# Rework of the GNN kernel's closing chunks: split gather, split pick helpers, row-wise scatter on the PE array, reordered closing layers

A Trainium2 kernel in raw Bass, reviewed for correctness before it was run.

## The reference

~~~python
import numpy as np
import jax
import jax.numpy as jnp
def _softmax(x, axis=-1):
    return jax.nn.softmax(x, axis=axis)
def _gelu(x):
    return jax.nn.gelu(x, approximate=True)
def _silu(x):
    return jax.nn.silu(x)
def _sigmoid(x):
    return jax.nn.sigmoid(x)
def _layernorm(x, axis=-1, eps=1e-05):
    m = jnp.mean(x, axis=axis, keepdims=True)
    v = jnp.var(x, axis=axis, keepdims=True)
    return (x - m) / jnp.sqrt(v + eps)
def _scatter_add(tgt, idx, src, axis=0):
    return tgt.at[idx].add(src)
def _segment_sum(src, seg, n):
    return jax.ops.segment_sum(src, seg, n)
kernel_name = 'mk_gnn_preln_d1_gnn_r8_fca230'
def setup_inputs(seed: int=0):
    np.random.seed(seed)
    _w = jnp.asarray
    def _rec_inputs():
        import jax
        import jax.numpy as jnp
        _gk = jax.random.key(seed)
        x = -0.000202 + 1 * jax.random.normal(jax.random.fold_in(_gk, 1), (6250, 64), jnp.float32)
        _s = jax.random.randint(jax.random.fold_in(_gk, 2), (100000,), 0, 6250, jnp.int32)
        _d = jax.random.randint(jax.random.fold_in(_gk, 3), (100000,), 0, 6250, jnp.int32)
        _loop = jnp.arange(6250, dtype=jnp.int32)
        src = jnp.concatenate([_s, _d, _loop])
        dst = jnp.concatenate([_d, _s, _loop])
        _o = jnp.argsort(dst, stable=True)
        src = src[_o]
        dst = dst[_o]
        edge_attr_64 = -5.16925e-05 + 1.00005 * jax.random.normal(jax.random.fold_in(_gk, 11), (206250, 64), jnp.float32)
        return (x, src, dst, edge_attr_64)
    x, src, dst, edge_attr_64 = _rec_inputs()
    def _L0_gnn_setup():
        import jax, jax.numpy as jnp
        import numpy as np
        N_NODES = 12500
        N_EDGES = 200000
        D = 64
        key = jax.random.key(seed)
        ks = jax.random.split(key, 7)
        x = jax.random.normal(ks[0], (N_NODES, D), dtype=jnp.float32)
        edge_index = jax.random.randint(ks[1], (2, N_EDGES), 0, N_NODES, dtype=jnp.int64)
        edge_attr = jax.random.normal(ks[2], (N_EDGES, D), dtype=jnp.float32)
        s = 1.0 / np.sqrt(D)
        W1 = jax.random.normal(ks[3], (D, D), dtype=jnp.float32) * s
        b1 = jnp.zeros((D,), dtype=jnp.float32)
        W2 = jax.random.normal(ks[4], (D, D), dtype=jnp.float32) * s
        b2 = jnp.zeros((D,), dtype=jnp.float32)
        return {'x': x, 'edge_index': edge_index, 'edge_attr': edge_attr, 'W1': W1, 'b1': b1, 'W2': W2, 'b2': b2}
    _L0_gnn_all = _L0_gnn_setup()
    _L0_gnn_in = {k: v for k, v in _L0_gnn_all.items() if k in ('W1', 'b1', 'W2', 'b2')}
    del _L0_gnn_all
    return {'x': x, 'src': src, 'dst': dst, 'edge_attr_64': edge_attr_64, 'L0_gnn_W1': _L0_gnn_in['W1'], 'L0_gnn_b1': _L0_gnn_in['b1'], 'L0_gnn_W2': _L0_gnn_in['W2'], 'L0_gnn_b2': _L0_gnn_in['b2']}
def reference(x, src, dst, edge_attr_64, L0_gnn_W1, L0_gnn_b1, L0_gnn_W2, L0_gnn_b2):
    import jax
    import jax.numpy as jnp
    def _L0_gnn_ref(x, edge_index, edge_attr, W1, b1, W2, b2):
        import jax, jax.numpy as jnp
        import numpy as np
        N_NODES = 12500
        N_EDGES = 200000
        D = 64
        src = edge_index[0]
        dst = edge_index[1]
        msg = jax.nn.relu(x[src] + edge_attr)
        agg = jax.ops.segment_sum(msg, dst, num_segments=x.shape[0])
        h = x + agg
        h = jax.nn.relu(h @ W1 + b1)
        return h @ W2 + b2
    edge_index = jnp.stack([src, dst])
    h = jnp.maximum(_layernorm(x, axis=-1), 0.0)
    x = x + _L0_gnn_ref(h, edge_index, edge_attr_64, L0_gnn_W1, L0_gnn_b1, L0_gnn_W2, L0_gnn_b2)
    return x
_drawn_inputs = setup_inputs
def setup_inputs(seed=0):
    import zlib
    import numpy as np
    out = dict(_drawn_inputs(seed))
    spreads = {'L0_gnn_b1': (0.0, 0.8), 'L0_gnn_b2': (0.0, 0.8)}
    factors = {}
    for name, (base, spread) in spreads.items():
        noise = np.random.default_rng([zlib.crc32(name.encode()), seed]).standard_normal(out[name].shape)
        drawn = base * np.exp(spread * noise) if base else spread * noise
        out[name] = jnp.asarray(drawn.astype(out[name].dtype))
    for name, factor in factors.items():
        out[name] = (out[name] * factor).astype(out[name].dtype)
    return out
~~~

## The kernel before

This version passed the check below.

Parts that the change does not touch are left out, as marked.

~~~python
from contextlib import ExitStack
import numpy as np
import concourse.bass as bass
from concourse import mybir
from concourse.alu_op_type import AluOpType as ALU
ACT = mybir.ActivationFunctionType
F32 = mybir.dt.float32
I32 = mybir.dt.int32
AX_X = mybir.AxisListType.X
P = 128
D = 64
EPS = 1e-5
N_NODES = 6250
N_EDGES = 206250
NODES_PER_PART = -(-N_NODES // P)
NODES_PAD = NODES_PER_PART * P
GROUP = 7
N_GROUPS = NODES_PER_PART // GROUP
assert N_GROUPS * GROUP == NODES_PER_PART
TILES_PER_CHUNK = 13
CHUNK = TILES_PER_CHUNK * P
N_CHUNKS = -(-N_EDGES // CHUNK)
EDGES_PAD = N_CHUNKS * CHUNK
SLOTS = 4
PAIR = 2
PAIRS = SLOTS // PAIR
TURNS = N_CHUNKS // SLOTS
assert TURNS * SLOTS == N_CHUNKS
MARGIN = 8
WIN = 64
AGG_COLS = MARGIN + NODES_PAD + WIN
BLOCK = 64
ENDS = 2
SEGMENT_STEPS = 3
N_BLOCKS = NODES_PAD // BLOCK
BANK = 512
TURN_ROWS = (4, GROUP - 4)
TURNS_BESIDE = ((0, 1, 2, 3), (4, 5), (6,), ())
FIRST_HALF = 4
NEAR_CHUNKS, FAR_CHUNKS = slice(0, 3 * SLOTS), slice(3 * SLOTS, N_CHUNKS)
PART = 192
FIRST_PART_TURN = 2
LOOP_PARTS = TURNS - FIRST_PART_TURN
LOOP_NODES = LOOP_PARTS * PART
LAST_NODES = 6048
END_PARTS = ((LOOP_NODES, LAST_NODES), (LAST_NODES, NODES_PAD))
END_COLS = NODES_PAD - LOOP_NODES
PENULT, LAST = LOOP_PARTS, LOOP_PARTS + 1
N_PARTS = LOOP_PARTS + len(END_PARTS)
LAST_CHUNK = -(-LAST_NODES * N_EDGES // (N_NODES * CHUNK)) + 1
assert LOOP_NODES < LAST_NODES and N_CHUNKS - SLOTS < LAST_CHUNK < N_CHUNKS
WEIGHT_LOADS = 6
PE_TILES = (4, 4, 4, 4)
PE_FIRST = (4, 4, 4, 4)
PE_MAX = max(PE_TILES)
PE_TURN = sum(PE_TILES)
CHUNKS_FREE = 2
CANDS_FREE = CHUNKS_FREE * PE_TILES[0]
assert PE_FIRST[-1] == PE_TILES[-1] and PE_MAX >= max(PE_FIRST)
CAND = GROUP
ROW_SLOT = 3
ROW_CHUNKS = [(t, ROW_SLOT) for t in (8, 15, 22, 29)]
ROWS_AT = 11
ROWS_A_LOAD = 4
KEY_BLOCKS = N_GROUPS
KEYS_BEHIND = 1
POOL_LOW = 3
WARM_ROWS = (P, P - 1, P // 2)
FIRST_NEAR = 1
NEAR_GROUPS = sum(len(g) for g in TURNS_BESIDE[:FIRST_NEAR + 1])
CAND_BANKS = 4
F16 = mybir.dt.float16
BF16 = mybir.dt.bfloat16
SCALE = 2048.0
assert D ** 0.5 * SCALE < 65504
ROUND = 1.5 * 2.0 ** 23
def pe_tiles(t, u):
    return PE_FIRST[u] if t == 0 else PE_TILES[u]
def row_tiles(t, u):
    return int((t, u) in ROW_CHUNKS)
def pool_tiles(t, u):
    return TILES_PER_CHUNK - pe_tiles(t, u) - row_tiles(t, u)
def pe_before(t, u, i=0):
    return sum(pe_tiles(c // SLOTS, c % SLOTS) for c in range(t * SLOTS + u)) + i
def pool_through(t, u):
    return sum(pool_tiles(k, u) for k in range(t + 1))
def rows_through(t, u):
    return P * (ROW_CHUNKS.index((t, u)) + 1)
def cand_bank(t, u, i):
    return pe_before(t, u, i) % CAND_BANKS
def bank_uses_before(t, u, i):
# ... lines 92 to 100 left out
def build(nc, x_rows, x_t, src_t, src_rows, src_keys, src_cands, dst_t, base_t, edges_t, w1, b1, w2, b2, out):
    h_table = nc.dram_tensor("h_table", [NODES_PAD, D], F32, kind="Internal").ap()
    h_store = h_table.rearrange("(a p b) d -> p a (b d)", a=N_GROUPS, p=P)
    key_table = nc.dram_tensor("key_table", [P, P * PE_MAX], F16, kind="Internal").ap()
    with ExitStack() as ctx:
        def sb(name, shape, dt=F32):
            return ctx.enter_context(nc.sbuf_tensor(name, shape, dt))
        def sem(name):
            return ctx.enter_context(nc.semaphore(name))
# ... lines 110 to 152 left out
        idx_all = sb("idx_all", [P, N_CHUNKS, TILES_PER_CHUNK], I32)
        idx_again = sb("idx_again", [P, TILES_PER_CHUNK], I32)
        edge_pair = [sb(f"edge_pair{h}", [P, PAIR, TILES_PER_CHUNK, D]) for h in range(PAIRS)]
        edge = [edge_pair[u // PAIR][:, u % PAIR, :, :] for u in range(SLOTS)]
        gath_wide = [sb(f"gath{u}", [P, TILES_PER_CHUNK + (u == ROW_SLOT), D]) for u in range(SLOTS)]
        gath = [gath_wide[u][:, 0:TILES_PER_CHUNK, :] for u in range(SLOTS)]
        row_idx = sb("row_idx", [len(ROW_CHUNKS), P], I32)
        parts = sb("parts", [P, ENDS, D, TILES_PER_CHUNK])
        msg = parts[:, 0, :, :].rearrange("p d r -> p (d r)").rearrange("p (r d) -> p r d", d=D)
        ends = [sb(f"ends{u}", [P, ENDS, D]) for u in range(SLOTS)]
        onehot = [sb(f"onehot{u}", [P, ENDS, WIN]) for u in range(SLOTS)]
        src_k = sb("src_k", [P, P * PE_MAX], I32)
        key_h = sb("key_h", [P, P * PE_MAX], F16)
        row_pick = sb("row_pick", [P, PAIR, P], F16)
        src_c = sb("src_c", [P, N_CHUNKS, PE_MAX], I32)
        warm = sb("warm", [P, len(WARM_ROWS), D])
        cand_mask = sb("cand_mask", [P, N_CHUNKS * PE_MAX, CAND])
        key_iota_i = sb("key_iota_i", [P, KEY_BLOCKS], I32)
        key_iota = sb("key_iota", [P, KEY_BLOCKS])
# ... lines 172 to 195 left out
        ps_edge = ctx.enter_context(nc.psum_tensor("ps_edge", [P, 2 * BANK], F32))
        ps = [ctx.enter_context(nc.psum_tensor(f"ps{i}", [P, BANK], F32)) for i in range(2)] + \
            [ps_edge[:, i * BANK:(i + 1) * BANK] for i in range(2)]
        edge_near = ps_edge[:, 0:TILES_PER_CHUNK * D].rearrange("p (r d) -> p r d", d=D)
        ps_cand = [ctx.enter_context(nc.psum_tensor(f"ps_cand{i}", [P, BANK], F32)) for i in range(CAND_BANKS)]
# ... lines 201 to 236 left out
        cands_ready = sem("cands_ready")
        masked = sem("masked")
        selected = sem("selected")
        first_idx_loaded = sem("first_idx_loaded")
        late_idx_loaded = sem("late_idx_loaded")
        row_idx_loaded = sem("row_idx_loaded")
        rows_landed = sem("rows_landed")
        edge_loaded = [sem(f"edge_loaded{h}") for h in range(PAIRS)]
        gathered = [sem(f"gathered{u}") for u in range(SLOTS)]
        slot_taken = sem("slot_taken")
        summed = sem("summed")
        edge_copied = sem("edge_copied")
        parted = sem("parted")
        ends_ready = sem("ends_ready")
        key_bias_made = sem("key_bias_made")
        key_distances = sem("key_distances")
        act_hots = sem("act_hots")
        scattered = sem("scattered")
        accumulated = sem("accumulated")
# ... lines 256 to 277 left out
        again_stored = sem("again_stored")
        def slot_rows(t, u):
            shift = int(u == ROW_SLOT and not row_tiles(t, u))
            return gath_wide[u][:, shift:shift + TILES_PER_CHUNK, :]
        def gather_rows(rows, idx, tiles, signal, released=None):
            for r in range(tiles):
                if released is not None and r in released:
                    nc.gpsimd.wait_ge(cands_ready, released[r])
                nc.gpsimd.indirect_dma_start(
                    out=rows[:, r, :], out_offset=None, in_=h_table,
                    in_offset=bass.IndirectOffsetOnAxis(ap=idx[:, r:r + 1], axis=0),
                ).then_inc(signal, 16)
        def first(t):
            return isinstance(t, int) and t == 0
        def back(t, u, n):
# ... lines 293 to 343 left out
        def _(sp):
# ... lines 345 to 415 left out
            with sp.If(flag > 0):
                with sp.Fori(0, N_CHUNKS) as c:
                    sp.wait_ge(g_free, c + 1)
                    sp.dma_start(idx_again[:, :].rearrange("p (c r) -> p c r", c=1), src_t[:, bass.ds(c, 1), :]
                                 ).then_inc(g_idx_loaded, 16)
                    sp.dma_start(edge_pair[0][:, 0:1, :, :], edges_t[:, bass.ds(c, 1), :, :]).then_inc(g_edge_loaded, 16)
                sp.wait_ge(out_stored, 16 * LAST)
                with sp.Fori(0, LOOP_PARTS) as k:
                    sp.dma_start(part_x[:, :], x_t[:, bass.ds(k * PART, PART)]).then_inc(again_loaded, 16)
                    sp.wait_ge(again_out, k + 1)
                    sp.sem_inc(store_begun, 1)
                    sp.dma_start(out[:, bass.ds(k * PART, PART)], part_out[:, :]).then_inc(again_stored, 16)
                    sp.wait_ge(again_stored, k * 16 + 16)
                    sp.sem_inc(store_begun, 1)
# ... lines 430 to 434 left out
        def _(pool):
# ... lines 436 to 447 left out
            nc.gpsimd.tensor_scalar(quot_k[0], src_k[:, :], 1.0 / CAND, -(CAND // 2) / CAND, ALU.mult,
                                    ALU.add).then_inc(key_step, 1)
            pool.wait_ge(key_step, 1)
            nc.gpsimd.tensor_scalar(quot_k[1], quot_k[0], ROUND, None, ALU.add).then_inc(key_step, 1)
            pool.wait_ge(key_step, 2)
            nc.gpsimd.tensor_scalar(key_h[:, :], quot_k[1], -ROUND, None, ALU.add).then_inc(keys_made, 1)
            pool.wait_ge(iota_made, 3)
            for i, n in enumerate(WARM_ROWS):
                nc.gpsimd.indirect_dma_start(
                    out=warm[0:n, i, :], out_offset=None, in_=x_rows.rearrange("p a b d -> (p a b) d"),
                    in_offset=bass.IndirectOffsetOnAxis(ap=iota_p[0:n, 0:1], axis=0),
                ).then_inc(warmed, 16)
            pool.wait_ge(first_idx_loaded, 16)
            pool.wait_ge(h_stored, 16 * N_GROUPS)
            def gather_chunk(t, u):
                if (t, u) == (1, 0):
                    pool.wait_ge(late_idx_loaded, 16)
                pool.wait_ge(summed, t * SLOTS + (u + 1))
                n, m, k = pool_tiles(t, u), pe_tiles(t, u), row_tiles(t, u)
                gather_rows(slot_rows(t, u)[:, k:, :], idx_all[:, t * SLOTS + u, k:], n, gathered[u],
                            {i * n // m: pe_before(t, u, i) + 1 for i in range(m)})
            pool.sem_inc(summed, SLOTS)
            pool.sem_inc(cands_ready, CANDS_FREE)
            for t in range(TURNS):
                for u in range(SLOTS):
                    gather_chunk(t, u)
            pool.wait_ge(warmed, 16 * len(WARM_ROWS))
            pool.wait_ge(flag_ready, 1)
            flag = pool.value_load(outside_i[0:1, 0:1], min_val=0, max_val=P)
            with pool.If(flag > 0):
# ... lines 478 to 483 left out
        def _(act):
# ... lines 485 to 539 left out
            def key_differences(t, u):
                n = pe_tiles(t, u) * P
                if u % PAIR == 0 or first(t):
                    act.wait_ge(key_loaded[u // PAIR], t * 16 + 16)
                if u >= 2 or not first(t):
                    act.wait_ge(cands_ready, pe_before(*back(t, u, 1)) + CANDS_FREE)
                for a in range(KEY_BLOCKS):
                    last = nc.scalar.activation(keyhot[u % 2][:, a, 0:n], key[u][:, P * PE_MAX - n:], ACT.Abs,
                                                bias=key_bias[:, a:a + 1])
                last.then_inc(key_distances, 1)
            def key_hots(t, u):
                n = pe_tiles(t, u) * P
# ... lines 552 to 554 left out
            def compare_keys(t, u):
                key_differences(t, u)
                key_hots(t, u)
            def copy_next(t, u):
                act.wait_ge(parted, t * SLOTS + u)
                copy_edges(t, u)
            act.sem_inc(act_hots, 1)
# ... lines 562 to 575 left out
            act.wait_ge(weights_loaded, 16 * WEIGHT_LOADS)
            for t in range(FIRST_PART_TURN, TURNS):
                for u in range(SLOTS):
                    if u == SLOTS - 1:
                        act.wait_ge(layer1_done, t - (FIRST_PART_TURN - 1))
                        first_relu(part_z1[:, :], part_bank[0], z1_ready)
                    copy_next(*back(t, u, 2))
                    compare_keys(t, u)
            copy_next(TURNS - 1, SLOTS - 2)
            copy_next(TURNS - 1, SLOTS - 1)
            act.wait_ge(layer1_done, PENULT + 1)
            first_relu(end_z1[:, end_cols(PENULT)], end_bank(PENULT, 0), z1_ready)
            act.wait_ge(flag_ready, 1)
            flag = act.value_load(outside_i[0:1, 0:1], min_val=0, max_val=P)
            with act.If(flag > 0):
                with act.Fori(0, N_CHUNKS) as c:
                    act.wait_ge(g_summed, c + 1)
                    nc.scalar.activation(msg, edge_sum, ACT.Relu).then_inc(g_msg, 1)
                with act.Fori(0, LOOP_PARTS) as k:
                    act.wait_ge(again_layer1, k + 1)
                    first_relu(part_z1[:, :], part_bank[0], again_z1)
                act.wait_ge(again_layer1, PENULT + 1)
                first_relu(end_z1[:, end_cols(PENULT)], end_bank(PENULT, 0), again_z1)
            act.wait_ge(layer1_done, LAST + 1)
            first_relu(end_z1[:, end_cols(LAST)], end_bank(LAST, 0), z1_ready)
        @block.vector
        def _(dve):
# ... lines 603 to 611 left out
            nc.vector.tensor_copy(key_iota[:, :], key_iota_i[:, :])
            nc.vector.tensor_scalar(key_bias[:, :], key_iota_i[:, :], -1.0, None, ALU.mult).then_inc(key_bias_made, 1)
            nc.vector.tensor_copy(iota_pf[:, :], iota_p[:, :])
            then(nc.vector.tensor_copy(iota_f[:, :], iota_i[:, :]))
            nc.vector.tensor_scalar(ident[:, :], iota_f[:, :], iota_pf[:, 0:1], None,
                                    ALU.is_equal).then_inc(ident_made, 1)
            for u in range(PAIR):
                last = nc.vector.tensor_scalar(row_pick[:, u, :], iota_pf[:, 0:1].to_broadcast([P, P]), float(u), None,
                                               ALU.is_equal)
            last.then_inc(row_picked, 1)
            def quotient(out, steps_of, n):
                then(nc.vector.tensor_scalar(steps_of[0], n, 1.0 / CAND, -(CAND // 2) / CAND, ALU.mult, ALU.add))
                then(nc.vector.tensor_scalar(steps_of[1], steps_of[0], ROUND, None, ALU.add))
                return nc.vector.tensor_scalar(out, steps_of[1], -ROUND, None, ALU.add)
            def compare_first_keys():
                dve.wait_ge(key_loaded[0], 16)
                for a in range(KEY_BLOCKS):
                    last = nc.vector.tensor_scalar(keyhot[0][:, a, :], key[0], key_iota[:, a:a + 1], 1.0 / SCALE,
                                                   ALU.is_equal, ALU.mult)
                last.then_inc(keyhot_ready, 1)
            for g in range(N_GROUPS):
                dve.wait_ge(x_loaded[g], 16)
# ... lines 634 to 667 left out
            def candidate_masks(t):
                n = SLOTS * PE_MAX
                return nc.vector.tensor_tensor(cand_mask[:, bass.ds(t * n, n), :],
                                               cand[:, bass.ds(t * SLOTS, SLOTS), :].rearrange("p c r -> p (c r)").unsqueeze(2)
                                               .to_broadcast([P, n, CAND]),
                                               iota_f[:, 0:CAND].unsqueeze(1).to_broadcast([P, n, CAND]),
                                               ALU.is_equal).then_inc(masks_made, 1)
            def candidate_numbers():
                then(nc.vector.tensor_copy(src_cf[:, :, :], src_c[:, :, :]))
# ... lines 677 to 695 left out
            def outside_edges():
# ... lines 697 to 705 left out
                                                    in1=low[:, :], op0=ALU.is_lt, op1=ALU.max))
                then(nc.vector.scalar_tensor_tensor(out=outside_0[:, :], in0=place_max[:, :], scalar=float(WIN),
                                                    in1=apart[:, :], op0=ALU.is_ge, op1=ALU.max))
                then(nc.vector.scalar_tensor_tensor(out=outside_1[:, :], in0=least_room[:, :],
                                                    scalar=0.0, in1=outside_0[:, :],
                                                    op0=ALU.is_lt, op1=ALU.max))
                nc.vector.scalar_tensor_tensor(out=outside[:, :], in0=last_base[:, :],
                                               scalar=float(LAST_NODES + MARGIN), in1=outside_1[:, :],
                                               op0=ALU.is_lt, op1=ALU.max).then_inc(outside_ready, 1)
            def combine(t, u, between=None, ready=None):
                c = t * SLOTS + u
                if u > 0 or not first(t):
                    dve.wait_ge(selected, pe_before(t, u))
                if u == 0:
                    dve.wait_ge(masks_made, t + 1)
                for i in range(pe_tiles(t, u)):
                    buf = cand_bank(t, u, i)
                    mask = cand_mask[:, bass.ds(c * PE_MAX + (PE_MAX - pe_tiles(t, u) + i), 1), :]
                    dve.wait_ge(cands_ready, pe_before(t, u, i) + (1 + CANDS_FREE))
                    nc.vector.tensor_tensor(picked[i][:, :, :],
                                            ps_cand[buf][:, 0:D * CAND].rearrange("p (d b) -> p d b", b=CAND),
                                            mask.to_broadcast([P, D, CAND]), ALU.mult).then_inc(masked, 1)
                    if ready is not None:
                        segment_step(i, *ready)
                    dve.wait_ge(masked, pe_before(t, u, i) + 1)
                    nc.vector.tensor_reduce(slot_rows(t, u)[:, TILES_PER_CHUNK - pe_tiles(t, u) + i, :], picked[i][:, :, :], AX_X,
                                            ALU.add).then_inc(selected, 1)
                if between is not None:
                    dve.wait_ge(layer2_done, between - (FIRST_PART_TURN - 1))
                    dve.wait_ge(part_loaded, between * 16 - 16 * (FIRST_PART_TURN - 1))
                    add_residual(part_out[:, :], part_x[:, :], part_bank[1], out_ready)
                if ready is not None:
                    for step in range(pe_tiles(t, u), SEGMENT_STEPS):
                        segment_step(step, *ready)
                if u % 2 and not first(t):
                    dve.wait_ge(scattered, c - SLOTS + 1)
                nc.vector.tensor_tensor(onehot[u][:, :, :], iota_f[:, 0:WIN].unsqueeze(1).to_broadcast([P, ENDS, WIN]),
                                        place[:, bass.ds(c, 1), :].rearrange("p c k -> p (c k)").unsqueeze(2)
                                        .to_broadcast([P, ENDS, WIN]),
                                        ALU.is_equal)
            def sum_edges(t, u):
                if near(t, u):
                    dve.wait_ge(edge_copied, t * SLOTS + u)
                else:
                    dve.wait_ge(edge_loaded[u // PAIR], t * 16 + 16)
                dve.wait_ge(gathered[u], 16 * pool_through(t, u))
                if row_tiles(t, u):
                    dve.wait_ge(rows_landed, 16 * rows_through(t, u))
                if alone(t, u):
                    dve.wait_ge(selected, pe_before(t, u, pe_tiles(t, u)))
                nc.vector.tensor_tensor(edge_near if near(t, u) else edge_sum, slot_rows(t, u),
                                        edge_near if near(t, u) else edge[u], ALU.add).then_inc(summed, 1)
            def part_edges(t, u):
                dve.wait_ge(summed, t * SLOTS + (u + 1 + SLOTS))
                for k in range(ENDS):
                    last = nc.vector.scalar_tensor_tensor(
                        out=parts[:, k, :, :], in0=(edge_near if near(t, u) else edge_sum).rearrange("p r d -> p d r"),
                        scalar=0.0,
                        in1=side[:, bass.ds(t * SLOTS + u, 1), k, :].rearrange("p c r -> p (c r)").unsqueeze(1)
                        .to_broadcast([P, D, TILES_PER_CHUNK]), op0=ALU.max, op1=ALU.mult)
                last.then_inc(parted, 1)
            def add_parts(t, u):
                dve.wait_ge(parted, t * SLOTS + u + 1)
                nc.vector.tensor_reduce(ends[u][:, :, :], parts[:, :, :, :], AX_X, ALU.add).then_inc(ends_ready, 1)
            def segment_step(step, t, u):
                if step == 0:
                    sum_edges(t, u)
                elif step == 1:
                    part_edges(t, u)
                elif step == 2:
                    add_parts(t, u)
            def window_base(t, u):
                return dve.value_load(base_i[0:1, bass.ds(t * SLOTS + u, 1)], min_val=0, max_val=N_NODES - 1)
            def accumulate(t, u, base=None, scattered_through=0, behind=False):
                if base is None:
                    base = window_base(t, u)
                dve.wait_ge(scattered, t * SLOTS + (u + 1 + scattered_through))
                if u % PAIR == 0 or not behind:
                    dve.wait_ge(accumulated, t * SLOTS + u + 1)
                window = bass.ds(base + MARGIN, WIN)
                nc.vector.tensor_tensor(agg[:, window], agg[:, window],
                                        scatter_window(t, u), ALU.add).then_inc(accumulated, 1)
            def chunk(t, u, since=2, between=None, late=(6, 5)):
                if u == 0:
                    candidate_masks(t)
# ... lines 791 to 806 left out
            dve.wait_ge(turned_copied, N_GROUPS * len(TURN_ROWS))
            nc.vector.memset(agg[0:D, MARGIN + NODES_PAD:], 0.0).then_inc(accumulated, 1)
            for u in range(SLOTS):
                chunk(1, u, late=(5,) if u == 1 else (6, 5))
# ... lines 811 to 814 left out
            covered_edges()
            least_covered()
            outside_edges()
            dve.wait_ge(weights_loaded, 16 * WEIGHT_LOADS)
            base_before = window_base(TURNS - 2, SLOTS - 1)
            bases = [window_base(TURNS - 1, u) for u in range(SLOTS)]
            for t in range(FIRST_PART_TURN, TURNS):
                for u in range(SLOTS):
                    chunk(t, u, between=t if u == SLOTS - 1 else None)
            combine(TURNS - 1, SLOTS - 1, None, (TURNS - 1, SLOTS - 2))
            accumulate(TURNS - 2, SLOTS - 1, base_before, 1)
            accumulate(TURNS - 1, 0, bases[0])
            for step in range(SEGMENT_STEPS):
                if step == SEGMENT_STEPS - 1:
                    dve.wait_ge(outside_counted, 1)
                    nc.vector.tensor_copy(outside_i[0:1, 0:1], ps_cand[3][0:1, BANK - 1:BANK]).then_inc(flag_ready, 1)
                segment_step(step, TURNS - 1, SLOTS - 1)
            accumulate(TURNS - 1, 1, bases[1], 1)
            accumulate(TURNS - 1, 2, bases[2])
            accumulate(TURNS - 1, 3, bases[3])
            dve.wait_ge(accumulated, 1 + N_CHUNKS)
            dve.wait_ge(layer2_done, PENULT + 1)
            add_residual(end_out[:, end_cols(PENULT)], end_x[:, end_cols(PENULT)], end_bank(PENULT, 1), out_ready)
            dve.wait_ge(flag_ready, 1)
            flag = dve.value_load(outside_i[0:1, 0:1], min_val=0, max_val=P)
            with dve.If(flag > 0):
                dve.wait_ge(out_stored, 16 * LAST)
                nc.vector.tensor_scalar(offset[:, :, :], place[:, :, :], 0.0, None, ALU.is_ge).then_inc(g_step, 1)
                dve.wait_ge(g_step, 1)
                nc.vector.scalar_tensor_tensor(out=offset[:, :, :], in0=place[:, :, :], scalar=float(WIN),
                                               in1=offset[:, :, :], op0=ALU.is_lt, op1=ALU.mult).then_inc(g_step, 1)
                dve.wait_ge(g_step, 2)
                for k, seen in enumerate((stray, stray_lo)):
                    nc.vector.tensor_tensor(seen[:, :, :], side[:, :, k, :], offset[:, :, k].unsqueeze(2)
                                            .to_broadcast([P, N_CHUNKS, TILES_PER_CHUNK]), ALU.mult).then_inc(g_step, 1)
                dve.wait_ge(g_step, 4)
                nc.vector.tensor_tensor(stray_lo[:, :, :], stray[:, :, :], stray_lo[:, :, :], ALU.max).then_inc(g_step, 1)
                dve.wait_ge(g_step, 5)
                nc.vector.scalar_tensor_tensor(out=stray_lo[:, :, :], in0=dst_i[:, :, :], scalar=1.0,
                                               in1=stray_lo[:, :, :], op0=ALU.add, op1=ALU.mult).then_inc(g_step, 1)
                dve.wait_ge(g_step, 6)
                nc.vector.tensor_tensor(stray[:, :, :], dst_i[:, :, :], stray_lo[:, :, :], ALU.subtract).then_inc(g_step, 1)
                dve.wait_ge(g_step, 7)
                nc.vector.memset(stray_lo[:, 0, 0:1], 0.0).then_inc(g_free, 1)
                with dve.Fori(0, N_CHUNKS) as c:
                    nc.vector.tensor_copy(stray_rel[:, :],
                                          stray[:, bass.ds(c, 1), :].rearrange("p c r -> p (c r)")).then_inc(g_step, 1)
                    dve.wait_ge(g_edge_loaded, c * 16 + 16)
                    dve.wait_ge(g_gathered, c * (16 * TILES_PER_CHUNK) + 16 * TILES_PER_CHUNK)
                    nc.vector.tensor_tensor(edge_sum, gath[0][:, :, :], edge[0],
                                            ALU.add).then_inc(g_summed, 1)
                    dve.wait_ge(g_msg, c + 1)
                    nc.vector.memset(stray_lo[:, 0, 0:1], 0.0).then_inc(g_free, 1)
                    with dve.Fori(0, N_BLOCKS) as b:
                        done = c * N_BLOCKS + b
                        dve.wait_ge(g_step, done + c + 8)
                        nc.vector.tensor_tensor(stray_hot, iota_grid(BLOCK),
                                                stray_rel[:, :].unsqueeze(2).to_broadcast([P, TILES_PER_CHUNK, BLOCK]),
                                                ALU.is_equal).then_inc(g_onehot, 1)
                        dve.wait_ge(g_onehot, done + 1)
                        nc.vector.tensor_scalar(stray_rel[:, :], stray_rel[:, :], -float(BLOCK), None,
                                                ALU.add).then_inc(g_step, 1)
                        dve.wait_ge(g_scattered, done + 1)
                        block = bass.ds(b * BLOCK + MARGIN, BLOCK)
                        nc.vector.tensor_tensor(agg[:, block], agg[:, block], ps[0][:, 0:BLOCK], ALU.add).then_inc(g_accumulated, 1)
                        dve.wait_ge(g_accumulated, done + 1)
                with dve.Fori(0, LOOP_PARTS) as k:
                    dve.wait_ge(again_layer2, k + 1)
                    dve.wait_ge(again_loaded, k * 16 + 16)
                    add_residual(part_out[:, :], part_x[:, :], part_bank[1], again_out)
                dve.wait_ge(again_layer2, PENULT + 1)
                add_residual(end_out[:, end_cols(PENULT)], end_x[:, end_cols(PENULT)], end_bank(PENULT, 1), again_out)
            dve.wait_ge(layer2_done, LAST + 1)
            add_residual(end_out[:, end_cols(LAST)], end_x[:, end_cols(LAST)], end_bank(LAST, 1), out_ready)
        @block.tensor
        def _(pe):
            def turn_h(g):
                pe.wait_ge(ident_made, 1)
                pe.wait_ge(h_ready, g + 1)
                for k, n in enumerate(TURN_ROWS):
                    if g >= 2:
                        pe.wait_ge(turned_copied, (g - 2) * len(TURN_ROWS) + k + 1)
                    for i in range(n):
                        last = nc.tensor.transpose(ps[turn_bank(g, k)][0:D, i * P:(i + 1) * P],
                                                   h_a[:, g * GROUP + sum(TURN_ROWS[:k]) + i, :], ident[:, :])
                    last.then_inc(turned, 1)
            def first_candidates():
                pe.wait_ge(keyhot_ready, 1)
                for a in range(KEY_BLOCKS):
                    pe.wait_ge(table_made, a + 1)
                    for i in range(pe_tiles(0, 0)):
# ... lines 906 to 911 left out
                        if a == KEY_BLOCKS - 1:
                            last.then_inc(cands_ready, 1)
            def candidates(t, u):
                c = t * SLOTS + u
                pe.wait_ge(act_hots, c + 1)
                for i in range(pe_tiles(t, u)):
                    bank = ps_cand[cand_bank(t, u, i)]
                    uses = bank_uses_before(t, u, i)
                    if uses is not None:
                        pe.wait_ge(masked, uses)
                    for a in range(KEY_BLOCKS):
                        for half in (table_hi, table_lo):
                            last = nc.tensor.matmul(bank[:, 0:D * CAND], keyhot[u % 2][:, a, i * P:(i + 1) * P],
                                                    half[:, a, :, :].rearrange("p d b -> p (d b)"),
                                                    start=(a == 0 and half is table_hi),
                                                    stop=(a == KEY_BLOCKS - 1 and half is table_lo))
                    last.then_inc(cands_ready, 1)
            def scatter_chunk(t, u):
                c = t * SLOTS + u
                if u % PAIR and not alone(t, u):
                    pe.wait_ge(accumulated, c + 1)
                pe.wait_ge(ends_ready, c + 1)
                scatter_ends(u, scatter_window(t, u), scattered)
            for g in TURNS_BESIDE[0][:2]:
                turn_h(g)
            pe.wait_ge(row_picked, 1)
            pe.wait_ge(keys_made, 1)
            for u in range(PAIR):
                nc.tensor.matmul(ps_cand[CAND_BANKS - 1 - u][:, 0:P * PE_MAX], row_pick[:, u, :], key_h[:, :],
# ... lines 941 to 946 left out
                for g in TURNS_BESIDE[u]:
                    turn_h(g)
            pe.wait_ge(turned_copied, N_GROUPS * len(TURN_ROWS))
            scatter_chunk(0, 0)
            def pair(t, u, layer):
                candidates(t, u)
                if layer and u >= PAIR:
                    pe.wait_ge(z1_ready, t - (FIRST_PART_TURN - 1))
                    second_layer(part_z1[:, :], part_bank[1], layer2_done)
                candidates(t, u + 1)
                scatter_chunk(*back(t, u, 3))
                scatter_chunk(*back(t, u, 2))
                if layer and u < PAIR:
                    first_layer(t * PART - FIRST_PART_TURN * PART, PART, part_bank[0], layer1_done)
            for u in range(0, SLOTS, PAIR):
                pair(1, u, False)
            pe.wait_ge(weights_loaded, 16 * WEIGHT_LOADS)
            for t in range(FIRST_PART_TURN, TURNS):
                for u in range(0, SLOTS, PAIR):
                    pair(t, u, True)
            scatter_chunk(TURNS - 1, 1)
            scatter_chunk(TURNS - 1, 2)
            pe.wait_ge(outside_ready, 1)
            pe.wait_ge(masked, pe_before(TURNS, 0))
            nc.tensor.matmul(ps_cand[3][0:1, BANK - 1:BANK], outside[:, :], ones_col[:, :], start=True,
                             stop=True).then_inc(outside_counted, 1)
            pe.wait_ge(accumulated, 1 + LAST_CHUNK)
            first_end_layer(PENULT, layer1_done)
            pe.wait_ge(out_ready, LOOP_PARTS)
            scatter_chunk(TURNS - 1, 3)
            pe.wait_ge(z1_ready, PENULT + 1)
            second_layer(end_z1[:, end_cols(PENULT)], end_bank(PENULT, 1), layer2_done)
            pe.wait_ge(flag_ready, 1)
            flag = pe.value_load(outside_i[0:1, 0:1], min_val=0, max_val=P)
            pe.wait_ge(accumulated, 1 + N_CHUNKS)
            with pe.If(flag > 0):
                with pe.Fori(0, N_CHUNKS) as c:
                    pe.wait_ge(g_msg, c + 1)
                    pe.sem_inc(g_begun, 1)
                    with pe.Fori(0, N_BLOCKS) as b:
                        pe.wait_ge(g_onehot, c * N_BLOCKS + b + 1)
# ... lines 988 to 996 left out
                first_end_layer(PENULT, again_layer1)
                pe.wait_ge(again_z1, PENULT + 1)
                second_layer(end_z1[:, end_cols(PENULT)], end_bank(PENULT, 1), again_layer2)
            first_end_layer(LAST, layer1_done)
            pe.wait_ge(z1_ready, LAST + 1)
            second_layer(end_z1[:, end_cols(LAST)], end_bank(LAST, 1), layer2_done)
def kernel(x, src, dst, edge_attr_64, L0_gnn_W1, L0_gnn_b1, L0_gnn_W2, L0_gnn_b2):
    from concourse import bacc
    from concourse.bass_utils import run_bass_kernel_spmd
    x = np.asarray(x)
    x_pad = np.zeros((NODES_PAD, D), x.dtype)
    x_pad[:N_NODES] = x
    extra = EDGES_PAD - N_EDGES
    src = np.concatenate([np.asarray(src), np.zeros(extra, np.int32)])
    src_pe = src.reshape(N_CHUNKS, P, TILES_PER_CHUNK)[:, :, -PE_MAX:].transpose(0, 2, 1)
    src_keys = np.zeros((P, PE_MAX * P), np.int32)
    src_keys[:N_CHUNKS] = src_pe.reshape(N_CHUNKS, PE_MAX * P)
    src_rows = np.stack([src.reshape(N_CHUNKS, P, TILES_PER_CHUNK)[t * SLOTS + u, :, 0] for t, u in ROW_CHUNKS])
    dst = np.concatenate([np.asarray(dst), np.asarray(dst)[N_EDGES - 1:].repeat(extra)])
    edges = np.full((EDGES_PAD, D), -1e30, np.float32)
    edges[:N_EDGES] = np.asarray(edge_attr_64)
    arrays = {
        "x_rows": x_pad.reshape(N_GROUPS, P, GROUP, D).transpose(1, 0, 2, 3),
        "x_t": x_pad.T,
# ... lines 1021 to 1034 left out
    args = [nc.dram_tensor(name, a.shape, mybir.dt.from_np(a.dtype), kind="ExternalInput").ap()
            for name, a in arrays.items()]
    args.append(nc.dram_tensor("out", [D, NODES_PAD], F32, kind="ExternalOutput").ap())
# ... lines 1038 to 1041 left out
~~~

## The change

The change shortens the serial tail after the last turn. The last chunk takes its PE-selected rows first, gathers its remaining rows in an early part of six and a late part of three, and sums and multiplies each part as it lands. For the last two chunks the reduction over rows moves from a VectorE reduce to accumulating matmuls that read the products directly. The penultimate output part's two layers run earlier, between the picks, and `combine` is broken into helpers so that the tail can interleave them.

~~~diff
--- before.py
+++ after.py
@@ -53,8 +53,10 @@
 PE_TILES = (4, 4, 4, 4)
 PE_FIRST = (4, 4, 4, 4)
 PE_MAX = max(PE_TILES)
 PE_TURN = sum(PE_TILES)
+END_LATE = 3
+END_EARLY = TILES_PER_CHUNK - END_LATE
 CHUNKS_FREE = 2
 CANDS_FREE = CHUNKS_FREE * PE_TILES[0]
 assert PE_FIRST[-1] == PE_TILES[-1] and PE_MAX >= max(PE_FIRST)
 CAND = GROUP
@@ -158,8 +160,9 @@
         gath = [gath_wide[u][:, 0:TILES_PER_CHUNK, :] for u in range(SLOTS)]
         row_idx = sb("row_idx", [len(ROW_CHUNKS), P], I32)
         parts = sb("parts", [P, ENDS, D, TILES_PER_CHUNK])
         msg = parts[:, 0, :, :].rearrange("p d r -> p (d r)").rearrange("p (r d) -> p r d", d=D)
+        rows_of = parts.rearrange("p k d r -> p k (d r)").rearrange("p k (r d) -> p k r d", d=D)
         ends = [sb(f"ends{u}", [P, ENDS, D]) for u in range(SLOTS)]
         onehot = [sb(f"onehot{u}", [P, ENDS, WIN]) for u in range(SLOTS)]
         src_k = sb("src_k", [P, P * PE_MAX], I32)
         key_h = sb("key_h", [P, P * PE_MAX], F16)
@@ -242,8 +245,9 @@
         row_idx_loaded = sem("row_idx_loaded")
         rows_landed = sem("rows_landed")
         edge_loaded = [sem(f"edge_loaded{h}") for h in range(PAIRS)]
         gathered = [sem(f"gathered{u}") for u in range(SLOTS)]
+        gathered_late = sem("gathered_late")
         slot_taken = sem("slot_taken")
         summed = sem("summed")
         edge_copied = sem("edge_copied")
         parted = sem("parted")
@@ -463,10 +467,17 @@
                 if (t, u) == (1, 0):
                     pool.wait_ge(late_idx_loaded, 16)
                 pool.wait_ge(summed, t * SLOTS + (u + 1))
                 n, m, k = pool_tiles(t, u), pe_tiles(t, u), row_tiles(t, u)
-                gather_rows(slot_rows(t, u)[:, k:, :], idx_all[:, t * SLOTS + u, k:], n, gathered[u],
-                            {i * n // m: pe_before(t, u, i) + 1 for i in range(m)})
+                released = {i * n // m: pe_before(t, u, i) + 1 for i in range(m)}
+                if not alone(t, u):
+                    gather_rows(slot_rows(t, u)[:, k:, :], idx_all[:, t * SLOTS + u, k:], n, gathered[u], released)
+                    return
+                early = n - END_LATE
+                gather_rows(slot_rows(t, u)[:, m:, :], idx_all[:, t * SLOTS + u, m:], early, gathered[u],
+                            {r: count for r, count in released.items() if r < early})
+                gather_rows(slot_rows(t, u)[:, END_EARLY:, :], idx_all[:, t * SLOTS + u, END_EARLY:], END_LATE, gathered_late,
+                            {r - early: count for r, count in released.items() if r >= early})
             pool.sem_inc(summed, SLOTS)
             pool.sem_inc(cands_ready, CANDS_FREE)
             for t in range(TURNS):
                 for u in range(SLOTS):
@@ -581,11 +592,11 @@
                         first_relu(part_z1[:, :], part_bank[0], z1_ready)
                     copy_next(*back(t, u, 2))
                     compare_keys(t, u)
             copy_next(TURNS - 1, SLOTS - 2)
-            copy_next(TURNS - 1, SLOTS - 1)
             act.wait_ge(layer1_done, PENULT + 1)
             first_relu(end_z1[:, end_cols(PENULT)], end_bank(PENULT, 0), z1_ready)
+            copy_next(TURNS - 1, SLOTS - 1)
             act.wait_ge(flag_ready, 1)
             flag = act.value_load(outside_i[0:1, 0:1], min_val=0, max_val=P)
             with act.If(flag > 0):
                 with act.Fori(0, N_CHUNKS) as c:
@@ -711,49 +722,55 @@
                                                     op0=ALU.is_lt, op1=ALU.max))
                 nc.vector.scalar_tensor_tensor(out=outside[:, :], in0=last_base[:, :],
                                                scalar=float(LAST_NODES + MARGIN), in1=outside_1[:, :],
                                                op0=ALU.is_lt, op1=ALU.max).then_inc(outside_ready, 1)
-            def combine(t, u, between=None, ready=None):
-                c = t * SLOTS + u
+            def begin_picks(t, u):
                 if u > 0 or not first(t):
                     dve.wait_ge(selected, pe_before(t, u))
                 if u == 0:
                     dve.wait_ge(masks_made, t + 1)
+            def mask_candidates(t, u, i):
+                c = t * SLOTS + u
+                mask = cand_mask[:, bass.ds(c * PE_MAX + (PE_MAX - pe_tiles(t, u) + i), 1), :]
+                dve.wait_ge(cands_ready, pe_before(t, u, i) + (1 + CANDS_FREE))
+                nc.vector.tensor_tensor(picked[i][:, :, :],
+                                        ps_cand[cand_bank(t, u, i)][:, 0:D * CAND].rearrange("p (d b) -> p d b", b=CAND),
+                                        mask.to_broadcast([P, D, CAND]), ALU.mult).then_inc(masked, 1)
+            def add_candidates(t, u, i):
+                column = i if alone(t, u) else pool_tiles(t, u) + i
+                dve.wait_ge(masked, pe_before(t, u, i) + 1)
+                nc.vector.tensor_reduce(slot_rows(t, u)[:, column, :], picked[i][:, :, :], AX_X, ALU.add).then_inc(selected, 1)
+            def window_onehot(t, u):
+                c = t * SLOTS + u
+                if u % 2 and not first(t):
+                    dve.wait_ge(scattered, c - SLOTS + 1)
+                nc.vector.tensor_tensor(onehot[u][:, :, :], iota_f[:, 0:WIN].unsqueeze(1).to_broadcast([P, ENDS, WIN]),
+                                        place[:, bass.ds(c, 1), :].rearrange("p c k -> p (c k)").unsqueeze(2)
+                                        .to_broadcast([P, ENDS, WIN]),
+                                        ALU.is_equal)
+            def combine(t, u, between=None, ready=None):
+                begin_picks(t, u)
                 for i in range(pe_tiles(t, u)):
-                    buf = cand_bank(t, u, i)
-                    mask = cand_mask[:, bass.ds(c * PE_MAX + (PE_MAX - pe_tiles(t, u) + i), 1), :]
-                    dve.wait_ge(cands_ready, pe_before(t, u, i) + (1 + CANDS_FREE))
-                    nc.vector.tensor_tensor(picked[i][:, :, :],
-                                            ps_cand[buf][:, 0:D * CAND].rearrange("p (d b) -> p d b", b=CAND),
-                                            mask.to_broadcast([P, D, CAND]), ALU.mult).then_inc(masked, 1)
+                    mask_candidates(t, u, i)
                     if ready is not None:
                         segment_step(i, *ready)
-                    dve.wait_ge(masked, pe_before(t, u, i) + 1)
-                    nc.vector.tensor_reduce(slot_rows(t, u)[:, TILES_PER_CHUNK - pe_tiles(t, u) + i, :], picked[i][:, :, :], AX_X,
-                                            ALU.add).then_inc(selected, 1)
+                    add_candidates(t, u, i)
                 if between is not None:
                     dve.wait_ge(layer2_done, between - (FIRST_PART_TURN - 1))
                     dve.wait_ge(part_loaded, between * 16 - 16 * (FIRST_PART_TURN - 1))
                     add_residual(part_out[:, :], part_x[:, :], part_bank[1], out_ready)
                 if ready is not None:
                     for step in range(pe_tiles(t, u), SEGMENT_STEPS):
                         segment_step(step, *ready)
-                if u % 2 and not first(t):
-                    dve.wait_ge(scattered, c - SLOTS + 1)
-                nc.vector.tensor_tensor(onehot[u][:, :, :], iota_f[:, 0:WIN].unsqueeze(1).to_broadcast([P, ENDS, WIN]),
-                                        place[:, bass.ds(c, 1), :].rearrange("p c k -> p (c k)").unsqueeze(2)
-                                        .to_broadcast([P, ENDS, WIN]),
-                                        ALU.is_equal)
+                window_onehot(t, u)
             def sum_edges(t, u):
                 if near(t, u):
                     dve.wait_ge(edge_copied, t * SLOTS + u)
                 else:
                     dve.wait_ge(edge_loaded[u // PAIR], t * 16 + 16)
                 dve.wait_ge(gathered[u], 16 * pool_through(t, u))
                 if row_tiles(t, u):
                     dve.wait_ge(rows_landed, 16 * rows_through(t, u))
-                if alone(t, u):
-                    dve.wait_ge(selected, pe_before(t, u, pe_tiles(t, u)))
                 nc.vector.tensor_tensor(edge_near if near(t, u) else edge_sum, slot_rows(t, u),
                                         edge_near if near(t, u) else edge[u], ALU.add).then_inc(summed, 1)
             def part_edges(t, u):
                 dve.wait_ge(summed, t * SLOTS + (u + 1 + SLOTS))
@@ -773,8 +790,32 @@
                 elif step == 1:
                     part_edges(t, u)
                 elif step == 2:
                     add_parts(t, u)
+            def end_columns(part):
+                return slice(0, END_EARLY) if part == 0 else slice(END_EARLY, TILES_PER_CHUNK)
+            def end_sum(part):
+                u, cols = SLOTS - 1, end_columns(part)
+                if part == 0:
+                    dve.wait_ge(edge_copied, N_CHUNKS - 1)
+                    dve.wait_ge(selected, pe_before(TURNS, 0))
+                    dve.wait_ge(gathered[u], 16 * (pool_through(TURNS - 1, u) - END_LATE))
+                else:
+                    dve.wait_ge(gathered_late, 16 * END_LATE)
+                nc.vector.tensor_tensor(edge_near[:, cols, :], slot_rows(TURNS - 1, u)[:, cols, :], edge_near[:, cols, :], ALU.add
+                                        ).then_inc(summed, 1)
+            def end_products(c, cols, summed_through):
+                dve.wait_ge(summed, summed_through)
+                if c == N_CHUNKS - 1:
+                    dve.wait_ge(scattered, c)
+                else:
+                    dve.wait_ge(ends_ready, c)
+                for k in range(ENDS):
+                    last = nc.vector.scalar_tensor_tensor(
+                        out=rows_of[:, k, cols, :], in0=edge_near[:, cols, :], scalar=0.0,
+                        in1=side[:, c, k, cols].unsqueeze(2).to_broadcast([P, cols.stop - cols.start, D]),
+                        op0=ALU.max, op1=ALU.mult)
+                last.then_inc(parted, 1)
             def window_base(t, u):
                 return dve.value_load(base_i[0:1, bass.ds(t * SLOTS + u, 1)], min_val=0, max_val=N_NODES - 1)
             def accumulate(t, u, base=None, scattered_through=0, behind=False):
                 if base is None:
@@ -820,18 +861,31 @@
             bases = [window_base(TURNS - 1, u) for u in range(SLOTS)]
             for t in range(FIRST_PART_TURN, TURNS):
                 for u in range(SLOTS):
                     chunk(t, u, between=t if u == SLOTS - 1 else None)
-            combine(TURNS - 1, SLOTS - 1, None, (TURNS - 1, SLOTS - 2))
-            accumulate(TURNS - 2, SLOTS - 1, base_before, 1)
-            accumulate(TURNS - 1, 0, bases[0])
-            for step in range(SEGMENT_STEPS):
-                if step == SEGMENT_STEPS - 1:
-                    dve.wait_ge(outside_counted, 1)
-                    nc.vector.tensor_copy(outside_i[0:1, 0:1], ps_cand[3][0:1, BANK - 1:BANK]).then_inc(flag_ready, 1)
-                segment_step(step, TURNS - 1, SLOTS - 1)
-            accumulate(TURNS - 1, 1, bases[1], 1)
-            accumulate(TURNS - 1, 2, bases[2])
+            t, u = TURNS - 1, SLOTS - 1
+            accumulate(t - 1, u, base_before, 1)
+            accumulate(t, 0, bases[0])
+            begin_picks(t, u)
+            mask_candidates(t, u, 0)
+            add_candidates(t, u, 0)
+            sum_edges(t, u - 1)
+            mask_candidates(t, u, 1)
+            end_products(N_CHUNKS - 2, slice(0, TILES_PER_CHUNK), N_CHUNKS - 1 + SLOTS)
+            add_candidates(t, u, 1)
+            window_onehot(t, u)
+            mask_candidates(t, u, 2)
+            add_candidates(t, u, 2)
+            mask_candidates(t, u, 3)
+            add_candidates(t, u, 3)
+            end_sum(0)
+            end_products(N_CHUNKS - 1, end_columns(0), N_CHUNKS + SLOTS)
+            accumulate(t, 1, bases[1], 1)
+            accumulate(t, 2, bases[2])
+            end_sum(1)
+            end_products(N_CHUNKS - 1, end_columns(1), N_CHUNKS + SLOTS + 1)
+            dve.wait_ge(outside_counted, 1)
+            nc.vector.tensor_copy(outside_i[0:1, 0:1], ps_cand[3][0:1, BANK - 1:BANK]).then_inc(flag_ready, 1)
             accumulate(TURNS - 1, 3, bases[3])
             dve.wait_ge(accumulated, 1 + N_CHUNKS)
             dve.wait_ge(layer2_done, PENULT + 1)
             add_residual(end_out[:, end_cols(PENULT)], end_x[:, end_cols(PENULT)], end_bank(PENULT, 1), out_ready)
@@ -925,11 +979,21 @@
                                                     half[:, a, :, :].rearrange("p d b -> p (d b)"),
                                                     start=(a == 0 and half is table_hi),
                                                     stop=(a == KEY_BLOCKS - 1 and half is table_lo))
                     last.then_inc(cands_ready, 1)
+            def scatter_rows(c, cols, done):
+                u = c % SLOTS
+                bank = scatter_window(c // SLOTS, u)
+                pe.wait_ge(parted, done)
+                for r in range(cols.start, cols.stop):
+                    for k in range(ENDS):
+                        last = nc.tensor.matmul(bank[k * D:(k + 1) * D, :], rows_of[:, k, r, :], onehot[u][:, k, :],
+                                                start=(r == 0), stop=(r == TILES_PER_CHUNK - 1))
+                if cols.stop == TILES_PER_CHUNK:
+                    last.then_inc(scattered, 1)
             def scatter_chunk(t, u):
                 c = t * SLOTS + u
-                if u % PAIR and not alone(t, u):
+                if u % PAIR:
                     pe.wait_ge(accumulated, c + 1)
                 pe.wait_ge(ends_ready, c + 1)
                 scatter_ends(u, scatter_window(t, u), scattered)
             for g in TURNS_BESIDE[0][:2]:
@@ -952,11 +1016,14 @@
                 candidates(t, u)
                 if layer and u >= PAIR:
                     pe.wait_ge(z1_ready, t - (FIRST_PART_TURN - 1))
                     second_layer(part_z1[:, :], part_bank[1], layer2_done)
-                candidates(t, u + 1)
+                if (t, u) != (TURNS - 1, PAIR):
+                    candidates(t, u + 1)
                 scatter_chunk(*back(t, u, 3))
                 scatter_chunk(*back(t, u, 2))
+                if (t, u) == (TURNS - 1, PAIR):
+                    candidates(t, u + 1)
                 if layer and u < PAIR:
                     first_layer(t * PART - FIRST_PART_TURN * PART, PART, part_bank[0], layer1_done)
             for u in range(0, SLOTS, PAIR):
                 pair(1, u, False)
@@ -964,19 +1031,22 @@
             for t in range(FIRST_PART_TURN, TURNS):
                 for u in range(0, SLOTS, PAIR):
                     pair(t, u, True)
             scatter_chunk(TURNS - 1, 1)
-            scatter_chunk(TURNS - 1, 2)
+            pe.wait_ge(accumulated, 1 + LAST_CHUNK)
+            pe.wait_ge(masked, pe_before(TURNS - 1, SLOTS - 1, 1))
+            first_end_layer(PENULT, layer1_done)
+            pe.wait_ge(z1_ready, PENULT + 1)
+            pe.wait_ge(masked, pe_before(TURNS - 1, SLOTS - 1, 2))
+            second_layer(end_z1[:, end_cols(PENULT)], end_bank(PENULT, 1), layer2_done)
+            scatter_rows(N_CHUNKS - 2, slice(0, TILES_PER_CHUNK), N_CHUNKS - 1)
             pe.wait_ge(outside_ready, 1)
             pe.wait_ge(masked, pe_before(TURNS, 0))
             nc.tensor.matmul(ps_cand[3][0:1, BANK - 1:BANK], outside[:, :], ones_col[:, :], start=True,
                              stop=True).then_inc(outside_counted, 1)
-            pe.wait_ge(accumulated, 1 + LAST_CHUNK)
-            first_end_layer(PENULT, layer1_done)
             pe.wait_ge(out_ready, LOOP_PARTS)
-            scatter_chunk(TURNS - 1, 3)
-            pe.wait_ge(z1_ready, PENULT + 1)
-            second_layer(end_z1[:, end_cols(PENULT)], end_bank(PENULT, 1), layer2_done)
+            scatter_rows(N_CHUNKS - 1, slice(0, END_EARLY), N_CHUNKS)
+            scatter_rows(N_CHUNKS - 1, slice(END_EARLY, TILES_PER_CHUNK), N_CHUNKS + 1)
             pe.wait_ge(flag_ready, 1)
             flag = pe.value_load(outside_i[0:1, 0:1], min_val=0, max_val=P)
             pe.wait_ge(accumulated, 1 + N_CHUNKS)
             with pe.If(flag > 0):
@@ -1007,9 +1077,10 @@
     x_pad = np.zeros((NODES_PAD, D), x.dtype)
     x_pad[:N_NODES] = x
     extra = EDGES_PAD - N_EDGES
     src = np.concatenate([np.asarray(src), np.zeros(extra, np.int32)])
-    src_pe = src.reshape(N_CHUNKS, P, TILES_PER_CHUNK)[:, :, -PE_MAX:].transpose(0, 2, 1)
+    src_pe = src.reshape(N_CHUNKS, P, TILES_PER_CHUNK)
+    src_pe = np.concatenate([src_pe[:-1, :, -PE_MAX:], src_pe[-1:, :, :PE_MAX]]).transpose(0, 2, 1)
     src_keys = np.zeros((P, PE_MAX * P), np.int32)
     src_keys[:N_CHUNKS] = src_pe.reshape(N_CHUNKS, PE_MAX * P)
     src_rows = np.stack([src.reshape(N_CHUNKS, P, TILES_PER_CHUNK)[t * SLOTS + u, :, 0] for t, u in ROW_CHUNKS])
     dst = np.concatenate([np.asarray(dst), np.asarray(dst)[N_EDGES - 1:].repeat(extra)])
~~~

## The check

The check is the build for the chip, then a run in the instruction-level simulator with its race detector on. The run must end, and the outputs must be finite and agree with the reference within bounds. The ways it can end:

A. it passes
B. a data race: two accesses to the same memory (SBUF, PSUM or DRAM) that nothing orders, a PSUM bank conflict among them
C. a semaphore race: a wait that different increments can meet, or an increment or clear that is not ordered with a wait and can change what the wait sees
D. deadlock or hang: instructions wait on each other for ever, whether the build finds the cycle, the simulator stops, or the run times out
E. NaN or inf turns up in an output or on the way
F. wrong values: finite, but they differ from the reference by more than the check allows
G. a read of memory that was never written or still holds another tile's data, or an access out of bounds
H. the build refuses the kernel: no space, an operand or instruction that the hardware rules do not allow, or a check of the builder such as low-precision accumulation
I. the chip stops the program with an error

## The review, before the run

Constants: 124 chunks of 13 tiles, 31 turns, four PE tiles per chunk (496 in all), `LAST_CHUNK` 121, `LOOP_PARTS` 29. Chunks (8,3), (15,3), (22,3) and (29,3) also have one row tile.

**Closing semaphores.**
- After the loop, picks reach chunk 122 and sums, products and ends reach chunk 121, so `parted` and `ends_ready` are 122.
- `end_products(N_CHUNKS - 2, ...)` waits `summed` 127 = 4 + 123. The two parts of chunk 123 wait 128 and 129. Each value has one producer.
- `parted` then goes 123, 124, 125, and `scatter_rows` waits exactly those values.

**`parts` reuse.** Chunk 122's products wait `ends_ready` 122, after the last reduce. Chunk 123's wait `scattered` 123, after PE has read chunk 122's. The late part writes rows 10–12 while PE reads rows 0–9, which are disjoint. Safe.

**`edge_near`.** ACT's last copy waits `parted` 123, and `end_sum(0)` waits `edge_copied` 123. Safe.

**Deadlock.**
- Moving `candidates(30,3)` behind scatters 119 and 120 lets VectorE accumulate both before picking.
- Mask 0 gives `masked` 493, which releases the first closing layer. ACT's relu follows, mask 1 releases the second layer, then comes `scatter_rows` of 122.
- ACT copies chunk 122 before waiting for `layer1_done`. No cycle found.

**PSUM accumulation.** `scatter_rows` opens each half at `r == 0`. The two halves lie in different quadrants, and no other matmul runs between chunk 123's two calls. The PSUM page's zero-region rule is respected. `scatter_window`, `end_bank` and `alone` are not shown; the new `masked` waits fit `end_bank` lying in candidate banks 0 and 1.

**Last gather.** Columns 0–3 come from PE, 4–9 from the early gather and 10–12 from the late one. The host takes the first four columns for the last chunk's keys. Consistent, if the hidden `src_cands` follows `src_pe`.

**Pick columns in ordinary chunks (least trust).** The old reduce wrote column `TILES_PER_CHUNK - pe_tiles(t, u) + i`, which is always 9 + i. The new `add_candidates` uses `column = i if alone(t, u) else pool_tiles(t, u) + i`. But `pool_tiles` also subtracts `row_tiles(t, u)`.
- In an ordinary chunk it is 9, so nothing changes.
- In (8,3) it is 13 − 4 − 1 = 8, so the picks go to columns 8–11.

Pool still gathers that chunk with k = 1 and n = 8 from `slot_rows(t, u)[:, k:, :]`, which is columns 1–8, and the row tile is column 0. Column 8 therefore has two writers: Pool's eighth indirect DMA and VectorE's first `tensor_reduce`.

Nothing orders those two writes. Before the reduce, VectorE waits on `selected`, `cands_ready` and `masked`. The interleaved `sum_edges(8,2)` waits on `gathered[2]`, a different slot. The wait on `gathered[3]` for this chunk is in `sum_edges(8,3)`, after all four picks.

On Pool's side the DMA waits for `summed` (the slot's previous use) and for `cands_ready` pacing. With the initial credit of 8, the pacing only shows candidates through chunk 33, not chunk 35's pick. This is an unordered write-write pair on SBUF, first met at chunk 35 and repeated in three more.

The values would also be wrong. The picked tiles sit one column early against `edge` and `side`, one gathered tile is lost or overwrites a pick, and column 12 keeps finite data from the slot's previous chunk. The race detector should stop the run before the outputs are compared. Column 12 was written earlier, so NaN or an unwritten read is not expected.

**Build.** `parts.rearrange` on the tensor itself, the broadcasts and the matmul shapes look legal.

Chances: A 3%, B 83%, C 2%, D 2%, E 1%, F 6%, G 1%, H 2%, I 0%.

Forecast: B.

## The result

The version failed with a data race.

~~~text
RaceCondition: Single-core race (core 0)
WRITE(gath3) without proper synchronization with prior op WRITE(gath3) that updates gathered3 to 1280, but this WRITE only waited on gathered3 >= 1152. The prior op is SDMA packets on SWDGE queue 0 (qPoolDynamic) engines 0,1,2,3,4,5,6,7,8,9,10,11,12,13,14,15 (#325 on engine 0).
Prior Instruction I-5423 :  PL DMACopy out=[dt.float32@gath3_set+512:[[896, 128], [1, 64]]] in=[dt.float32@h_table_set:[[64, 6272], [1, 64]], dt.int32@idx_all_set+463:[[1612, 128], [1, 1]], R[Pool_last_index_5421]] queue=qPoolDynamic mode=Copy oob_is_err=True cce_op=AluOpType.bypass single_packet=False ant_dge_precooked=False  update:S[gathered3]+=16
Current Instruction I-11783 : DVE TensorReduce wait:S[masked]>=141 out=[dt.float32@gath3_set+512:[[896, 128], [1, 64]]] in=[dt.float32@picked0_set:[[448, 128], [7, 64], [1, 7]]] op=AluOpType.add axis=AxisListType.X  update:S[selected]++1
~~~

## The repair

A later version passed the same check. Against the failing version:

~~~diff
--- before.py
+++ after.py
@@ -730,19 +730,19 @@
                     dve.wait_ge(masks_made, t + 1)
             def mask_candidates(t, u, i):
                 c = t * SLOTS + u
                 mask = cand_mask[:, bass.ds(c * PE_MAX + (PE_MAX - pe_tiles(t, u) + i), 1), :]
                 dve.wait_ge(cands_ready, pe_before(t, u, i) + (1 + CANDS_FREE))
                 nc.vector.tensor_tensor(picked[i][:, :, :],
                                         ps_cand[cand_bank(t, u, i)][:, 0:D * CAND].rearrange("p (d b) -> p d b", b=CAND),
                                         mask.to_broadcast([P, D, CAND]), ALU.mult).then_inc(masked, 1)
             def add_candidates(t, u, i):
-                column = i if alone(t, u) else pool_tiles(t, u) + i
+                column = i if alone(t, u) else TILES_PER_CHUNK - pe_tiles(t, u) + i
                 dve.wait_ge(masked, pe_before(t, u, i) + 1)
                 nc.vector.tensor_reduce(slot_rows(t, u)[:, column, :], picked[i][:, :, :], AX_X, ALU.add).then_inc(selected, 1)
             def window_onehot(t, u):
                 c = t * SLOTS + u
                 if u % 2 and not first(t):
                     dve.wait_ge(scattered, c - SLOTS + 1)
                 nc.vector.tensor_tensor(onehot[u][:, :, :], iota_f[:, 0:WIN].unsqueeze(1).to_broadcast([P, ENDS, WIN]),
                                         place[:, bass.ds(c, 1), :].rearrange("p c k -> p (c k)").unsqueeze(2)
                                         .to_broadcast([P, ENDS, WIN]),
~~~

## Why

**The fault** is the column that `add_candidates` writes: `column = i if alone(t, u) else pool_tiles(t, u) + i`. The code before the change wrote `TILES_PER_CHUNK - pe_tiles(t, u) + i`. The two agree only where a chunk has no row tile, because `pool_tiles` returns `TILES_PER_CHUNK - pe_tiles(t, u) - row_tiles(t, u)`. `ROW_CHUNKS` names four chunks with one row tile: (8, 3), (15, 3), (22, 3) and (29, 3). Their numbers are 35, 63, 91 and 119.

In chunk 35 the intended layout of the slot is as follows.
- Column 0 holds the row tile.
- Columns 1–8 hold Pool's eight gathers, since `gather_rows` gets `slot_rows(t, u)[:, k:, :]` with k = 1 and n = 8.
- Columns 9–12 hold the four picks.

The failing version starts the picks at 13 − 4 − 1 = 8. Column 8 then has two writers, Pool's eighth DMA and VectorE's first `tensor_reduce`.

**The message** matches number by number.
- The wait `masked>=141` is `pe_before(t, u, i) + 1`. So `pe_before` is 140 = 35 × 4, which is chunk 35 with i = 0. The operand `picked0` agrees.
- Both outputs are `gath3_set+512`. A row of the slot is 896 = 14 × 64 elements, and 512 / 64 is column 8. A row chunk has shift 0, so column 8 of `slot_rows` is column 8 of the tensor.
- The DMA's index is `idx_all_set+463` = 35 × 13 + 8, the entry for column 8.
- `gathered3` stands at 1152 = 16 × 72 after eight chunks of nine gathers in this slot. The eight gathers of chunk 35 bring it to 1280, so the prior op is the eighth.

VectorE's last known wait on `gathered[3]` is 1152, from the slot's previous chunk. The wait for 1280 is in `sum_edges(8, 3)`, which follows all four picks. Pool paces its gathers on `summed` and `cands_ready`, and neither of them orders this DMA against the reduce. Two unordered writes to one column are the reported race.

**The repair** changes one expression, back to `TILES_PER_CHUNK - pe_tiles(t, u) + i`, which is 9 + i in every chunk that takes this branch, the four row chunks included. Pool's columns and the picks are disjoint again, so no order between them is needed. This cures the fault and does not merely silence the checker: the picks sit again beside the matching columns of `edge` and `side`. The diff shown holds no other change, and the repaired version passed. The new tail, the late gather and `scatter_rows` are untouched by the repair, so none of them caused this failure.

A wait for 1280 on `gathered[3]` before the picks of chunk 35 would order the two writes but leave the wrong address. Each pick would be added to the edge one column early, the gathered row of column 8 would be overwritten, and column 12 would keep data of chunk 31. That variant is not run.

**Not settled.** The run stopped at the race, so no wrong output was seen. That the values would be wrong follows from the column arithmetic only.

## On a chip

Yes. By the code, the picks of four chunks land one column early whatever the timing, so those chunks would give wrong sums on a chip too, and column 8 would hold whichever write came last. The Trainium skill's page "DMA: Bandwidth & Descriptors" says only the full completion count shows that a DMA's data has landed, and VectorE does not wait for this DMA's count before the reduce, so nothing in the code would order the two writes there either; no chip run is shown.

## The review in hindsight

The review chose B and named the line, the column and the chunk. The deciding step was "But `pool_tiles` also subtracts `row_tiles(t, u)`": it compared the new index with the old one for the chunks in `ROW_CHUNKS` and did not stop at an ordinary chunk, where both start at 9.

It then placed "Pool's eighth indirect DMA" on the same column 8 and looked for a wait between the two. It found that the one on `gathered[3]` comes only after the picks. The tool message confirms each of these: `gath3_set+512`, `gathered3` at 1152 against 1280, and `masked` at 141. The repair changed just that expression. No real flaw in the reasoning shows.

## What to carry to other kernels

When a refactor replaces an index expression by a helper that seems equal, evaluate both for every special case the helper knows, not only for the common trip. Here the two agreed in ordinary chunks and differed by one in the four with a row tile. When a race report names two writers of one buffer, first decode the offsets and ask whether both should write there at all. If the address is wrong, an added wait may quiet the report but leaves the wrong layout.
